# A change to a kernel

A Trainium2 kernel in raw Bass. Each change is traced through the code before it is run; then its result is given, and at the end why.

## The inputs

From the reference program:

~~~python
kernel_name = 'mk_vit_tower_cls_d1_tok_img1024_r4_e984e3'
~~~

The reference program's inputs, by name, type and shape:

~~~text
x: float32 [32, 3, 96, 96]
cls_tok: float32 [1, 1, 256]
L0_tok_W: float32 [256, 768]
L0_tok_b: float32 [256]
L0_tok_class_token: float32 [1, 1, 256]
L0_tok_pos_embedding: float32 [1, 37, 256]
L0_attn_wq_lat: float32 [256, 64]
L0_attn_wk_lat: float32 [256, 64]
L0_attn_wv_lat: float32 [256, 64]
L0_attn_wq_heads: float32 [64, 256]
L0_attn_wk_heads: float32 [64, 256]
L0_attn_wv_heads: float32 [64, 256]
L0_attn_w_proj: float32 [256, 256]
L0_attn_b_proj: float32 [256]
L0_ffn_Win: float32 [256, 64]
L0_ffn_bin_: float32 [64]
L0_ffn_W1: float32 [64, 16]
L0_ffn_b1: float32 [64, 16]
L0_ffn_W2: float32 [64, 16]
L0_ffn_b2: float32 [64]
L0_ffn_Wout: float32 [64, 256]
L0_ffn_bout: float32 [256]
~~~

## The kernel

This version passes the check below. Parts that the changes do not touch are left out, as marked.

~~~python
from contextlib import ExitStack
import concourse.bass as bass
from concourse import mybir
F32 = mybir.dt.float32
BF16 = mybir.dt.bfloat16
ALU = mybir.AluOpType
ACT = mybir.ActivationFunctionType
AX_X = mybir.AxisListType.X
IMAGES = 32
PATCH = 16
GRID = 6
NP = GRID * GRID
T = NP + 2
D = 256
DC = D // 128
# ... lines 16 to 19 left out
HD = D // HEADS
STRIPS = HEADS // 2
# ... lines 22 to 27 stand in the diff
HALF = QT // 2
S3 = 3
CH = [(0, 3), (3, 3), (6, 2)]
# ... lines 31 to 33 left out
def build(nc, xT, wT, posT, tokb, clsT, pos0T, wq_lat, wk_lat, wv_lat, wq_heads, wk_heads, wv_heads,
          w_proj, b_proj, Win, bin_, W1, b1, W2, b2, Wout, bout, ident_c, causal_c, parity_c, block_c, out):
    with ExitStack() as ctx:
        def sb(name, shape, dt=F32):
            return ctx.enter_context(nc.sbuf_tensor(name, shape, dt))
        def ps(name, shape):
            return ctx.enter_context(nc.psum_tensor(name, shape, F32))
        def sem(name):
            return ctx.enter_context(nc.semaphore(name))
        ident = sb("ident", [128, 128])
# ... lines 44 to 53 left out
        wlat = sb("wlat", [128, DC, 3 * LAT])
# ... lines 55 to 61 stand in the diff
        fb1 = sb("fb1", [128, INNER])
        fw2 = sb("fw2", [128, INNER])
        fb2 = sb("fb2", [128, 1])
        neg_b1 = sb("neg_b1", [128, INNER])
# ... lines 66 to 78 stand in the diff
        xn = sb("xn", [HALF, 2, D])
        xnT = sb("xnT", [128, DC, QT])
        lat_qk = sb("lat_qk", [128, QT])
        lat_v = sb("lat_v", [LAT, QB, S3, T])
        Qm = sb("Qm", [128, DC, QB, 2, T])
        Kt = sb("Kt", [128, DC, QB, T])
        Vc = sb("Vc", [S3 * T, QB, D])
        Vbd = sb("Vbd", [S3 * T, QB, STRIPS, 2, VW])
        smax = sb("smax", [HALF, ROWS, QB * DC])
        P = sb("P", [HALF, QB, STRIPS, T])
        PT = sb("PT", [S3 * T, QB, len(CH), 2 * T])
# ... lines 90 to 98 stand in the diff
        xn2 = sb("xn2", [HALF, 2, D])
        xn2T = sb("xn2T", [128, DC, QT])
        s = sb("s", [128, HALF])
# ... lines 102 to 133 stand in the diff
        lat_done, lat_kept = sem("lat_done"), sem("lat_kept")
        V_done, V_copied, V_kept = sem("V_done"), sem("V_copied"), sem("V_kept")
        Q_done, Q_kept = sem("Q_done"), sem("Q_kept")
        K_done, K_kept = sem("K_done"), sem("K_kept")
        S_done, max_done, sub_done, exp_done = sem("S_done"), sem("max_done"), sem("sub_done"), sem("exp_done")
# ... lines 139 to 160 stand in the diff
            sp.dma_start(w_tok[:], wT).then_inc(w_tok_in, 16)
            sp.dma_start(posb[:], posT).then_inc(setup_in, 16)
            sp.dma_start(tok_bias[:], tokb).then_inc(setup_in, 16)
            sp.dma_start(cls2[:], clsT).then_inc(setup_in, 16)
# ... lines 165 to 185 stand in the diff
                rows = slice(64 * t, 64 * t + 64)
                pool.dma_start(wout[rows, :], Wout).then_inc(ffn_in, 16)
                pool.dma_start(fbin[rows, :], bin_.rearrange("(m a) -> m a", a=1)).then_inc(ffn_in, 16)
                pool.dma_start(fw1[rows, :], W1).then_inc(ffn_in, 16)
# ... lines 190 to 197 stand in the diff
            pool.wait_ge(heads_in, 16 * 7)
            for b in range(QB):
                pool.tensor_copy(Vbd[:, b, :, :, HD], block[:].unsqueeze(2).to_broadcast([S3 * T, STRIPS, 2]))\
                    .then_inc(set_pool, 1)
            pool.wait_ge(ffn_in, 16 * 14)
# ... lines 203 to 214 stand in the diff
                for i in range(2):
                    pool.wait_ge(V_copied, 2 * q + i + 1)
                    for b in (2 * i, 2 * i + 1):
                        last = pool.tensor_tensor(
                            Vbd[:, b, :, :, 0:HD], Vc[:, b, :].rearrange("p (s a d) -> p s a d", s=STRIPS, a=2),
# ... lines 220 to 247 stand in the diff
            act.dma_start(causal[:], causal_c).then_inc(heads_in, 16)
# ... lines 249 to 253 left out
            act.dma_start(wqk_heads[LAT:128, :], wk_heads).then_inc(heads_in, 16)
# ... lines 255 to 281 stand in the diff
                                   scale=parity[:, a:a + 1]).then_inc(Q_kept, 1)
                act.wait_ge(K_done, q + 1)
                act.activation(Kt[:].rearrange("p c b t -> p (c b t)"), k_ps, ACT.Copy).then_inc(K_kept, 1)
            def exponentials(q):
                for r in range(ROWS):
                    act.wait_ge(sub_done, ROWS * q + r + 1)
# ... lines 288 to 294 stand in the diff
                    act.activation(PT[:, 2 * i:2 * i + 2, :, :], PT_ps[i], ACT.Copy).then_inc(PT_kept, 1)
            def keep_yT(q):
                act.wait_ge(yT_done, q + 1)
                for u in range(2):
                    act.activation(yT[:].rearrange("p c (t u) n -> p c t u n", u=2)[:, :, :, u, :],
                                   yT_ps[u], ACT.Copy).then_inc(yT_kept, 1)
# ... lines 301 to 324 stand in the diff
            dve.memset(rsum[:], 1.0).then_inc(set_dve, 1)
            dve.wait_ge(setup_in, 16 * 4)
            for c in range(DC):
                dve.tensor_scalar(posb[:, c, :], posb[:, c, :], tok_bias[:, c:c + 1], None, ALU.add).then_inc(set_dve, 1)
            for b in range(QB):
                dve.tensor_copy(hT[:, :, b, 0], cls2[:, :, 0]).then_inc(set_dve, 1)
                dve.tensor_tensor(hT[:, :, b, 1], cls2[:, :, 1], pos0[:], ALU.add).then_inc(set_dve, 1)
            dve.wait_ge(heads_in, 16 * 7)
            dve.tensor_copy(ident_bf[:], ident[0:HALF, 0:HALF]).then_inc(set_dve, 1)
            dve.tensor_copy(causal_bf[:], causal[:].unsqueeze(1).to_broadcast([HALF, QB * DC, T])).then_inc(set_dve, 1)
            dve.wait_ge(psum_clear, 1)
# ... lines 336 to 379 stand in the diff
                    for u in range(2):
# ... lines 381 to 387 stand in the diff
                    dve.tensor_tensor(y[:, t, :].rearrange("p (s a d) -> p s a d", s=STRIPS, a=2),
# ... lines 389 to 450 stand in the diff
        @blk.tensor
        def _(pe):
            mm = pe.matmul
            pe.wait_ge(heads_in, 16 * 7)
# ... lines 455 to 464 stand in the diff
                                  start=(k == 0), stop=(k == KC - 1))
# ... lines 466 to 477 stand in the diff
                        last = pe.transpose(xnT_ps[:, c, t * HALF:(t + 1) * HALF], xn[:, t, c * 128:(c + 1) * 128],
                                            ident[0:HALF, 0:HALF])
# ... lines 480 to 486 stand in the diff
                    last = mm(lv_ps.rearrange("p b t -> p (b t)"), wlat[:, c, 2 * LAT:3 * LAT], xnT[:, c, :],
                              start=(c == 0), stop=(c == DC - 1))
# ... lines 489 to 502 stand in the diff
                last.then_inc(Q_done, 1)
                for c in range(DC):
                    last = mm(k_ps[:, c * QT:(c + 1) * QT], wqk_heads[LAT:128, c * 128:(c + 1) * 128],
                              lat_qk[LAT:128, :], start=True, stop=True)
                last.then_inc(K_done, 1)
# ... lines 508 to 514 stand in the diff
                for n in range(QB * DC):
                    b, c = divmod(n, DC)
                    for r in range(ROWS):
                        strip = slice(32 * r, 32 * r + 32)
                        last = mm(scores[:, r, n, :], Qm[strip, c, b, :, :].rearrange("p a t -> p (a t)"),
                                  Kt[strip, c, b, :], start=False, stop=(n == QB * DC - 1), skip_group_check=True)
                        if n == QB * DC - 1:
# ... lines 522 to 530 stand in the diff
                            last = pe.transpose(PT_ps[i][0:n * T, b, j, :],
# ... lines 532 to 541 stand in the diff
                        for a in range(2):
                            for u in range(2):
                                b = 2 * t + u
                                last = mm(y_ps[t][64 * u:64 * u + T, s0:s0 + n, a, :],
                                          PT[0:n * T, b, j, a * T:(a + 1) * T], Vbd[0:n * T, b, s0:s0 + n, a, :],
                                          start=True, stop=True)
                    last.then_inc(y_done, 1)
            def y_transposes(q):
                pe.wait_ge(y_made, 2 * q + 2)
                pe.nop(nofuse=True)
                for t in range(2):
                    for c in range(DC):
                        for u in range(2):
# ... lines 555 to 624 stand in the diff
    from concourse.bass_utils import run_bass_kernel_spmd as run
    a = {k: np.ascontiguousarray(v) for k, v in inputs.items()}
    def halves(v):
        return v.reshape(DC, 128, -1).transpose(1, 0, 2)
    x = a["x"].reshape(NQ, QB, 3, GRID, PATCH, GRID, PATCH).transpose(0, 2, 4, 6, 1, 3, 5)
    x = x.reshape(NQ, KC, 128, QB * NP).transpose(0, 2, 1, 3).reshape(NQ, 128, KC * QB * NP)
    key, row = np.arange(T), np.arange(HALF) % T
    arrays = {
# ... lines 633 to 635 left out
        "tokb": halves(a["L0_tok_b"][:, None])[:, :, 0],
        "clsT": halves(np.concatenate([a["cls_tok"][0], a["L0_tok_class_token"][0]]).T),
        "pos0T": halves(a["L0_tok_pos_embedding"][0, :1].T)[:, :, 0],
    }
    for name in ("wq_lat", "wk_lat", "wv_lat", "wq_heads", "wk_heads", "wv_heads", "w_proj", "b_proj"):
# ... lines 641 to 646 stand in the diff
    arrays["block_c"] = (np.arange(S3 * T)[:, None] // T == np.arange(STRIPS)[None, :] % S3).astype(np.float32)
    nc = bacc.Bacc("TRN2", target_bir_lowering=False, num_devices=1)
    feed, aps = {}, []
    for name, v in arrays.items():
# ... lines 651 to 657 stand in the diff
~~~

## The check

Each version is built for the chip and then run in the instruction-level simulator with its race detector on. The run must end, and the outputs must be finite and agree with the reference within bounds. A version can fail by a data race, a semaphore race, a deadlock, NaN or inf, wrong values, a read of memory that it has not written, or a refusal by the build. The simulator fills memory that was never written with NaN and refuses most reads of bytes that still belong to an earlier tile.

## Change 1, to the kernel above

~~~diff
--- before.py
+++ after.py
@@ -22,6 +22,7 @@
 ROWS = 4
 M = 64
 INNER = 16
+ACT_INNER = 10
 QB = 4
 NQ = IMAGES // QB
 QT = QB * T
@@ -55,7 +56,7 @@
         wqk_heads = sb("wqk_heads", [128, D])
         wvh = sb("wvh", [LAT, D])
         wproj = sb("wproj", [128, DC, D])
-        bproj = sb("bproj", [HALF, D])
+        bproj = sb("bproj", [128, DC])
         win = sb("win", [128, DC, M])
         fbin = sb("fbin", [128, 1])
         fw1 = sb("fw1", [128, INNER])
@@ -66,13 +67,12 @@
         w2b1 = sb("w2b1", [128, INNER])
         gconst = sb("gconst", [128, 2])
         wout = sb("wout", [128, D])
-        boutb = sb("boutb", [HALF, D])
+        boutb = sb("boutb", [128, DC])
         minus_half = sb("minus_half", [HALF, 2])
         x_sb = sb("x_sb", [128, KC, QB * NP])
         hT = sb("hT", [128, DC, QB, T])
-        h = sb("h", [HALF, 2, D])
-        hb = sb("hb", [HALF, 2, D])
-        stats1 = sb("stats1", [HALF, 2, 6])
+        h_bias = sb("h_bias", [128, NQ, DC, QT])
+        st1 = sb("st1", [HALF, 2, 6])
         mv1 = sb("mv1", [HALF, 2, 2])
         ve1 = sb("ve1", [HALF, 2])
         rstd1 = sb("rstd1", [HALF, 2])
@@ -90,9 +90,9 @@
         rsum = sb("rsum", [64 + T, 2, STRIPS * 2])
         y = sb("y", [64 + T, 2, D])
         yT = sb("yT", [128, DC, QB, T])
-        h2 = sb("h2", [HALF, 2, D])
-        h2b = sb("h2b", [HALF, 2, D])
-        stats2 = sb("stats2", [HALF, 2, 6])
+        h2T = sb("h2T", [128, DC, QT])
+        h2_bias = sb("h2_bias", [128, NQ, DC, QT])
+        st2 = sb("st2", [HALF, 2, 6])
         mv2 = sb("mv2", [HALF, 2, 2])
         ve2 = sb("ve2", [HALF, 2])
         rstd2 = sb("rstd2", [HALF, 2])
@@ -102,32 +102,33 @@
         hid = sb("hid", [128, INNER, HALF])
         hidw = sb("hidw", [128, INNER + 1, HALF])
         g = sb("g", [128, HALF])
-        o = sb("o", [HALF, 2, D])
+        o = sb("o", [128, DC, 2, HALF])
         bank = ps("bank", [128, 8, 512])
         scores = bank[0:HALF, 0:ROWS, 0:QB * DC * T].rearrange("p r (n k) -> p r n k", k=T)
-        q_ps = bank[:, 0, 0:DC * QT]
-        k_ps = bank[:, 1, 0:DC * QT]
-        v_ps = [bank[0:S3 * T, 2 + i, :].rearrange("p (b d) -> p b d", b=2) for i in range(2)]
         hT_ps = bank[:, 4, 0:DC * QB * NP].rearrange("p (c n) -> p c n", c=DC)
-        PT_ps = [bank[0:S3 * T, 5 + i, 0:2 * len(CH) * 2 * T].rearrange("p (b j n) -> p b j n", b=2, j=len(CH))
+        xn2T_ps = bank[:, 5, 0:DC * QT].rearrange("p (c n) -> p c n", c=DC)
+        o_ps = [bank[:, 6 + t, 0:DC * HALF].rearrange("p (c n) -> p c n", c=DC) for t in range(2)]
+        PT_ps = [bank[0:S3 * T, i, 0:2 * len(CH) * 2 * T].rearrange("p (b j n) -> p b j n", b=2, j=len(CH))
                  for i in range(2)]
-        h_ps = bank[0:HALF, 7, :].rearrange("p (t d) -> p t d", t=2)
+        h_ps = bank[0:HALF, 2, :].rearrange("p (t d) -> p t d", t=2)
+        s_ps = bank[:, 3, 0:HALF]
         y_ps = [bank[0:64 + T, 4 + t, 0:STRIPS * 2 * VW].rearrange("p (s a v) -> p s a v", s=STRIPS, a=2)
                 for t in range(2)]
-        xnT_ps = bank[:, 6, 0:DC * QT].rearrange("p (c n) -> p c n", c=DC)
+        v_ps = [bank[0:S3 * T, 6 + i, :].rearrange("p (b d) -> p b d", b=2) for i in range(2)]
+        yT_ps = [bank[:, u, 0:DC * 2 * T].rearrange("p (c t n) -> p c t n", c=DC, t=2) for u in range(2)]
+        xnT_ps = bank[:, 3, 0:DC * QT].rearrange("p (c n) -> p c n", c=DC)
+        q_ps = bank[:, 4, 0:DC * QT]
+        k_ps = bank[:, 5, 0:DC * QT]
+        proj_ps = bank[:, 6, 0:DC * QT].rearrange("p (c n) -> p c n", c=DC)
         lqk_ps = bank[:, 7, 0:QT]
         lv_ps = bank[0:LAT, 7, QT:2 * QT].rearrange("p (b t) -> p b t", b=QB)
-        yT_ps = [bank[:, 4 + u, 0:DC * 2 * T].rearrange("p (c t n) -> p c t n", c=DC, t=2) for u in range(2)]
-        o_ps = [bank[0:HALF, 6 + t, 0:D] for t in range(2)]
-        proj_ps = bank[0:HALF, 4, :].rearrange("p (t d) -> p t d", t=2)
-        xn2T_ps = bank[:, 5, 0:DC * QT].rearrange("p (c n) -> p c n", c=DC)
-        s_ps = bank[:, 6, 0:HALF]
+        h2_ps = bank[0:HALF, 5, :].rearrange("p (t d) -> p t d", t=2)
         w_tok_in, setup_in, heads_in, proj_in, ffn_in = (
             sem("w_tok_in"), sem("setup_in"), sem("heads_in"), sem("proj_in"), sem("ffn_in"))
         x_in = sem("x_in")
         psum_clear, set_dve, set_pool = sem("psum_clear"), sem("set_dve"), sem("set_pool")
         hT_done, hT_kept = sem("hT_done"), sem("hT_kept")
-        h_done, h_kept = sem("h_done"), sem("h_kept")
+        h_done = sem("h_done")
         st1_done, mv1_done, ve1_done, rstd1_done, xn_made = (
             sem("st1_done"), sem("mv1_done"), sem("ve1_done"), sem("rstd1_done"), sem("xn_made"))
         xnT_done, xnT_kept = sem("xnT_done"), sem("xnT_kept")
@@ -139,22 +140,27 @@
         PT_done, PT_kept = sem("PT_done"), sem("PT_kept")
         y_done, rsum_done, y_made = sem("y_done"), sem("rsum_done"), sem("y_made")
         yT_done, yT_kept = sem("yT_done"), sem("yT_kept")
-        proj_done, h2_made = sem("proj_done"), sem("h2_made")
-        hb_made, h2b_made = sem("hb_made"), sem("h2b_made")
+        proj_done, h2T_made, h2_done = sem("proj_done"), sem("h2T_made"), sem("h2_done")
+        h_bias_made, h2_bias_made = sem("h_bias_made"), sem("h2_bias_made")
         st2_done, mv2_done, ve2_done, rstd2_done, xn2_made = (
             sem("st2_done"), sem("mv2_done"), sem("ve2_done"), sem("rstd2_done"), sem("xn2_made"))
         xn2T_done, xn2T_kept = sem("xn2T_done"), sem("xn2T_kept")
         s_done, s_kept = sem("s_done"), sem("s_kept")
-        hid_made, hidw_made, g_made = sem("hid_made"), sem("hidw_made"), sem("g_made")
+        act_hid, dve_hid = sem("act_hid"), sem("dve_hid")
+        hidw_made, g_made = sem("hidw_made"), sem("g_made")
         o_done, o_made, o_out = sem("o_done"), sem("o_made"), sem("o_out")
+        o_free = sem("o_free")
         x_v = xT.rearrange("q p n -> q p n")
-        out_v = out.rearrange("(q i) t d -> q (i t) d", i=QB).rearrange("q (a r) d -> q r a d", a=2)
         blk = ctx.enter_context(nc.Block())
+        def again(n):
+            return not isinstance(n, int) or n >= 1
         def steps(eng, step):
-            step(0, first=True)
-            with eng.Fori(1, NQ - 1) as i:
-                step(i)
-            step(NQ - 1, last=True)
+            step(0, lambda n: 0 <= n < NQ)
+            step(1, lambda n: 0 <= n < NQ)
+            with eng.Fori(2, NQ - 2) as q:
+                step(q, lambda n: True)
+            step(NQ - 2, lambda n: 0 <= n < NQ)
+            step(NQ - 1, lambda n: 0 <= n < NQ)
         @blk.sync
         def _(sp):
             sp.dma_start(x_sb[:].rearrange("p k n -> p (k n)"), x_v[0]).then_inc(x_in, 16)
@@ -165,21 +171,26 @@
             sp.dma_start(pos0[:], pos0T).then_inc(setup_in, 16)
             sp.dma_start(wproj[:], w_proj.rearrange("(c p) n -> p c n", p=128)).then_inc(proj_in, 16)
             sp.dma_start(win[:], Win.rearrange("(c p) n -> p c n", p=128)).then_inc(proj_in, 16)
+            sp.sem_inc(o_free, 1)
             def load(q):
                 sp.wait_ge(hT_done, q)
                 sp.dma_start(x_sb[:].rearrange("p k n -> p (k n)"),
                              x_v[bass.ds(q, 1)].rearrange("a p n -> (a p) n")).then_inc(x_in, 16)
             def store(q):
                 sp.wait_ge(o_made, q + 1)
-                sp.dma_start(out_v[bass.ds(q, 1)].rearrange("a r t d -> (a r) t d"), o[:]).then_inc(o_out, 16)
-            def step(i, first=False, last=False):
-                if not last:
-                    load(i + 1)
-                if not first:
-                    store(i - 1)
+                sp.dma_start(out[bass.ds(q, 1)].rearrange("a p n -> (a p) n"),
+                             o[:].rearrange("p c t n -> p (c t n)")).then_inc(o_out, 16)
+                sp.wait_ge(o_out, 16 * (q + 1))
+                sp.sem_inc(o_free, 1)
+            def step(q, have):
+                if have(q + 2):
+                    load(q + 2)
+                if have(q - 2):
+                    store(q - 2)
+            load(1)
             steps(sp, step)
+            store(NQ - 2)
             store(NQ - 1)
-            sp.wait_ge(o_out, 16 * NQ)
         @blk.gpsimd
         def _(pool):
             for t in range(2):
@@ -190,8 +201,8 @@
                 pool.dma_start(fb1[rows, :], b1).then_inc(ffn_in, 16)
                 pool.dma_start(fw2[rows, :], W2).then_inc(ffn_in, 16)
                 pool.dma_start(fb2[rows, :], b2.rearrange("(m a) -> m a", a=1)).then_inc(ffn_in, 16)
-            pool.dma_start(bproj[:], b_proj.rearrange("(a n) -> a n", a=1).broadcast_to([HALF, D])).then_inc(ffn_in, 16)
-            pool.dma_start(boutb[:], bout.rearrange("(a n) -> a n", a=1).broadcast_to([HALF, D])).then_inc(ffn_in, 16)
+            pool.dma_start(bproj[:], b_proj).then_inc(ffn_in, 16)
+            pool.dma_start(boutb[:], bout).then_inc(ffn_in, 16)
             pool.memset(minus_half[:], -0.5).then_inc(set_pool, 1)
             pool.memset(Vbd[:], 0.0).then_inc(set_pool, 1)
             pool.wait_ge(set_pool, 2)
@@ -203,12 +214,18 @@
             def rstd(ve, r, ready, done, n):
                 pool.wait_ge(ready, n + 1)
                 pool.tensor_tensor(r[:], ve[:], minus_half[:], ALU.pow).then_inc(done, 1)
-            def weigh_hidden(q):
-                pool.wait_ge(hid_made, q + 1)
-                if not isinstance(q, int) or q >= 1:
-                    pool.wait_ge(g_made, q)
-                pool.tensor_tensor(hidw[:, 0:INNER, :], hid[:],
-                                   fw2[:].unsqueeze(2).to_broadcast([128, INNER, HALF]), ALU.mult).then_inc(hidw_made, 1)
+            def weigh_hidden(q, part):
+                rows = slice(0, ACT_INNER // 2) if part == 0 else slice(ACT_INNER // 2, INNER)
+                if part == 0:
+                    pool.wait_ge(act_hid, 2 * q + 1)
+                    if again(q):
+                        pool.wait_ge(g_made, q)
+                else:
+                    pool.wait_ge(act_hid, 2 * q + 2)
+                    pool.wait_ge(dve_hid, q + 1)
+                n = rows.stop - rows.start
+                pool.tensor_tensor(hidw[:, rows, :], hid[:, rows, :],
+                                   fw2[:, rows].unsqueeze(2).to_broadcast([128, n, HALF]), ALU.mult).then_inc(hidw_made, 1)
             def spread_v(q, first_quad=False):
                 if not first_quad:
                     pool.wait_ge(y_done, 2 * q)
@@ -220,28 +237,34 @@
                             block[:].unsqueeze(2).unsqueeze(3).to_broadcast([S3 * T, STRIPS, 2, HD]), ALU.mult)
                 last.then_inc(V_kept, 1)
             def add_bproj(q):
-                pool.wait_ge(h_kept, q + 1)
-                pool.tensor_tensor(hb[:], h[:], bproj[:].unsqueeze(1).to_broadcast([HALF, 2, D]), ALU.add).then_inc(hb_made, 1)
-            rstd(ve1, rstd1, ve1_done, rstd1_done, 0)
+                pool.wait_ge(hT_kept, q + 1)
+                pool.tensor_tensor(h_bias[:, bass.ds(q, 1), :, :].rearrange("p a c n -> p (a c) n"),
+                                   hT[:].rearrange("p c b t -> p c (b t)"),
+                                   bproj[:].unsqueeze(2).to_broadcast([128, DC, QT]), ALU.add).then_inc(h_bias_made, 1)
+            def add_bout(q):
+                pool.wait_ge(h2T_made, q + 1)
+                pool.tensor_tensor(h2_bias[:, bass.ds(q, 1), :, :].rearrange("p a c n -> p (a c) n"), h2T[:],
+                                   boutb[:].unsqueeze(2).to_broadcast([128, DC, QT]), ALU.add).then_inc(h2_bias_made, 1)
+            def norm1(q):
+                rstd(ve1, rstd1, ve1_done, rstd1_done, q)
+                add_bproj(q)
+            norm1(0)
             spread_v(0, first_quad=True)
-            add_bproj(0)
-            def step(i, first=False, last=False):
-                if not last:
-                    rstd(ve1, rstd1, ve1_done, rstd1_done, i + 1)
-                if not first:
-                    weigh_hidden(i - 1)
-                if not last:
-                    spread_v(i + 1)
-                rstd(ve2, rstd2, ve2_done, rstd2_done, i)
-                pool.wait_ge(h2_made, i + 1)
-                if not last:
-                    add_bproj(i + 1)
-                if not first:
-                    pool.wait_ge(o_made, i)
-                pool.tensor_tensor(h2b[:], h2[:], boutb[:].unsqueeze(1).to_broadcast([HALF, 2, D]), ALU.add)\
-                    .then_inc(h2b_made, 1)
+            norm1(1)
+            def step(q, have):
+                if have(q + 2):
+                    norm1(q + 2)
+                if have(q - 1):
+                    weigh_hidden(q - 1, 0)
+                if have(q + 1):
+                    spread_v(q + 1)
+                if have(q - 1):
+                    weigh_hidden(q - 1, 1)
+                rstd(ve2, rstd2, ve2_done, rstd2_done, q)
+                add_bout(q)
             steps(pool, step)
-            weigh_hidden(NQ - 1)
+            weigh_hidden(NQ - 1, 0)
+            weigh_hidden(NQ - 1, 1)
         @blk.scalar
         def _(act):
             act.dma_start(ident[:], ident_c).then_inc(heads_in, 16)
@@ -255,27 +278,25 @@
             act.dma_start(wvh[:], wv_heads).then_inc(heads_in, 16)
             act.wait_ge(heads_in, 16 * 7)
             act.wait_ge(psum_clear, 1)
-            def keep_h(q):
-                act.wait_ge(h_done, q + 1)
-                if not isinstance(q, int) or q >= 1:
-                    act.wait_ge(hb_made, q)
-                    act.wait_ge(xn_made, 2 * q)
-                act.activation(h[:], h_ps, ACT.Copy).then_inc(h_kept, 1)
             def keep_xnT(q):
                 act.wait_ge(xnT_done, q + 1)
                 act.activation(xnT[:], xnT_ps, ACT.Copy).then_inc(xnT_kept, 1)
             def keep_lat(q):
                 act.wait_ge(lat_done, q + 1)
+                if again(q):
+                    act.wait_ge(K_done, q)
                 act.activation(lat_qk[:], lqk_ps, ACT.Copy).then_inc(lat_kept, 1)
                 act.activation(lat_v[:], lv_ps.unsqueeze(2).to_broadcast([LAT, QB, S3, T]), ACT.Copy).then_inc(lat_kept, 1)
             def copy_v(q):
-                if not isinstance(q, int) or q >= 1:
+                if again(q):
                     act.wait_ge(V_kept, q)
                 for i in range(2):
                     act.wait_ge(V_done, 2 * q + i + 1)
                     act.activation(Vc[:, 2 * i:2 * i + 2, :], v_ps[i], ACT.Copy).then_inc(V_copied, 1)
             def keep_qk(q):
                 act.wait_ge(Q_done, q + 1)
+                if again(q):
+                    act.wait_ge(S_done, ROWS * q)
                 for a in range(2):
                     act.activation(Qm[:, :, :, a, :].rearrange("p c b t -> p (c b) t"),
                                    q_ps.rearrange("p (n t) -> p n t", t=T), ACT.Copy,
@@ -288,7 +309,7 @@
                     Pr = P[:].rearrange("p b (c r) k -> p b c r k", r=ROWS)[:, :, :, r, :]
                     act.activation(Pr, Pr, ACT.Exp, scale=SCALE).then_inc(exp_done, 1)
             def keep_PT(q):
-                if not isinstance(q, int) or q >= 1:
+                if again(q):
                     act.wait_ge(y_done, 2 * q)
                 for i in range(2):
                     act.wait_ge(PT_done, 2 * q + i + 1)
@@ -301,24 +322,44 @@
             def keep_xn2T(q):
                 act.wait_ge(xn2T_done, q + 1)
                 act.activation(xn2T[:], xn2T_ps, ACT.Copy).then_inc(xn2T_kept, 1)
-            keep_h(0)
+            def hidden(q, part):
+                if part == 0:
+                    act.wait_ge(s_kept, q + 1)
+                    if again(q):
+                        act.wait_ge(hidw_made, 2 * q)
+                for k in range(ACT_INNER // 2 * part, ACT_INNER // 2 * (part + 1)):
+                    last = act.activation(hid[:, k, :], s[:], ACT.Relu, bias=fb1[:, k:k + 1],
+                                          scale=fw1[:, k:k + 1])
+                last.then_inc(act_hid, 1)
             keep_xnT(0)
             keep_lat(0)
             copy_v(0)
             keep_qk(0)
-            def step(i, first=False, last=False):
-                exponentials(i)
-                keep_PT(i)
-                if not last:
-                    keep_h(i + 1)
-                    keep_xnT(i + 1)
-                    keep_lat(i + 1)
-                keep_yT(i)
-                if not last:
-                    copy_v(i + 1)
-                    keep_qk(i + 1)
-                keep_xn2T(i)
+            keep_xnT(1)
+            keep_lat(1)
+            act.wait_ge(ffn_in, 16 * 14)
+            def step(q, have):
+                exponentials(q)
+                if have(q - 1):
+                    keep_xn2T(q - 1)
+                keep_PT(q)
+                if have(q - 1):
+                    hidden(q - 1, 0)
+                if have(q + 1):
+                    copy_v(q + 1)
+                keep_yT(q)
+                if have(q + 2):
+                    keep_xnT(q + 2)
+                if have(q + 1):
+                    keep_qk(q + 1)
+                if have(q - 1):
+                    hidden(q - 1, 1)
+                if have(q + 2):
+                    keep_lat(q + 2)
             steps(act, step)
+            keep_xn2T(NQ - 1)
+            hidden(NQ - 1, 0)
+            hidden(NQ - 1, 1)
         @blk.vector
         def _(dve):
             dve.memset(bank[:], 0.0).then_inc(psum_clear, 1)
@@ -336,44 +377,57 @@
             dve.wait_ge(set_dve, 3 + 2 * QB + 2)
             def keep_hT(q):
                 dve.wait_ge(hT_done, q + 1)
-                if not isinstance(q, int) or q >= 1:
+                if again(q):
                     dve.wait_ge(h_done, q)
-                dve.tensor_tensor(hT[:].rearrange("p c b t -> p c b t")[:, 0, :, 2:T],
+                    dve.wait_ge(h_bias_made, q)
+                dve.tensor_tensor(hT[:, 0, :, 2:T],
                                   hT_ps[:, 0, :].rearrange("p (b n) -> p b n", b=QB),
                                   posb[:, 0, :].unsqueeze(1).to_broadcast([128, QB, NP]), ALU.add)
                 dve.tensor_tensor(hT[:, 1, :, 2:T],
                                   hT_ps[:, 1, :].rearrange("p (b n) -> p b n", b=QB),
                                   posb[:, 1, :].unsqueeze(1).to_broadcast([128, QB, NP]), ALU.add).then_inc(hT_kept, 1)
-            def norm(src, stats, mv, ve, r, dst, st_done, mv_done, ve_done, r_done, made, n, kept, free):
-                dve.wait_ge(kept, n + 1)
-                for t in range(2):
-                    dve.bn_stats(stats[:, t, :], src[:, t, :]).then_inc(st_done, 1)
+            def stats(src, st, mv, ve, st_done, mv_done, ve_done, n, ready):
+                dve.wait_ge(ready, n + 1)
+                for t in range(2):
+                    dve.bn_stats(st[:, t, :], src[:, t, :]).then_inc(st_done, 1)
                 dve.wait_ge(st_done, 2 * n + 2)
                 dve.nop(nofuse=True)
                 for t in range(2):
-                    dve.bn_aggr(mv[:, t, :], stats[:, t, :]).then_inc(mv_done, 1)
+                    dve.bn_aggr(mv[:, t, :], st[:, t, :]).then_inc(mv_done, 1)
                 dve.wait_ge(mv_done, 2 * n + 2)
                 dve.tensor_scalar(ve[:], mv[:, :, 1], EPS, None, ALU.add).then_inc(ve_done, 1)
+            def normalize(src, mv, r, dst, r_done, made, n, free):
                 dve.wait_ge(r_done, n + 1)
-                if not isinstance(n, int) or n >= 1:
+                if again(n):
                     dve.wait_ge(free, n)
                 for t in range(2):
                     dve.tensor_scalar(dst[:, t, :], src[:, t, :], mv[:, t, 0:1], r[:, t:t + 1],
                                       ALU.subtract, ALU.mult).then_inc(made, 1)
-            def norm1(q):
-                norm(h, stats1, mv1, ve1, rstd1, xn, st1_done, mv1_done, ve1_done, rstd1_done, xn_made, q, h_kept, xnT_done)
+            def stats1(q):
+                stats(h_ps, st1, mv1, ve1, st1_done, mv1_done, ve1_done, q, h_done)
+            def normalize1(q):
+                normalize(h_ps, mv1, rstd1, xn, rstd1_done, xn_made, q, xnT_done)
+            def stats2(q):
+                stats(h2_ps, st2, mv2, ve2, st2_done, mv2_done, ve2_done, q, h2_done)
+            def normalize2(q):
+                normalize(h2_ps, mv2, rstd2, xn2, rstd2_done, xn2_made, q, xn2T_done)
             def softmax(q):
-                if not isinstance(q, int) or q >= 1:
+                if again(q):
                     dve.wait_ge(PT_done, 2 * q)
-                for r in range(ROWS):
+                def row_max(r):
                     dve.wait_ge(S_done, ROWS * q + r + 1)
                     dve.tensor_reduce(smax[:, r, :], scores[:, r, :, :], AX_X, ALU.max).then_inc(max_done, 1)
-                for r in range(ROWS):
+                def subtract(r):
                     dve.wait_ge(max_done, ROWS * q + r + 1)
                     dve.tensor_tensor(P[:].rearrange("p b (c r) k -> p b c r k", r=ROWS)[:, :, :, r, :],
                                       scores[:, r, :, :].rearrange("p (b c) k -> p b c k", b=QB),
                                       smax[:, r, :].rearrange("p (b c) -> p b c", b=QB).unsqueeze(3)
                                       .to_broadcast([HALF, QB, DC, T]), ALU.subtract).then_inc(sub_done, 1)
+                row_max(0)
+                for r in range(1, ROWS):
+                    row_max(r)
+                    subtract(r - 1)
+                subtract(ROWS - 1)
             def weighted_values(q):
                 for t in range(2):
                     dve.wait_ge(y_done, 2 * q + t + 1)
@@ -381,7 +435,7 @@
                         rows = slice(64 * u, 64 * u + T)
                         last = dve.reciprocal(rsum[rows, t, :].rearrange("p (s a) -> p s a", a=2), y_ps[t][rows, :, :, HD])
                     last.then_inc(rsum_done, 1)
-                if not isinstance(q, int) or q >= 1:
+                if again(q):
                     dve.wait_ge(yT_done, q)
                 for t in range(2):
                     dve.wait_ge(rsum_done, 2 * q + t + 1)
@@ -389,62 +443,77 @@
                                       y_ps[t][:, :, :, 0:HD],
                                       rsum[:, t, :].rearrange("p (s a) -> p s a", a=2).unsqueeze(3)
                                       .to_broadcast([64 + T, STRIPS, 2, HD]), ALU.mult).then_inc(y_made, 1)
-            def residual_norm2(q):
+            def residual2(q):
                 dve.wait_ge(proj_done, q + 1)
-                dve.wait_ge(hb_made, q + 1)
-                if not isinstance(q, int) or q >= 1:
-                    dve.wait_ge(h2b_made, q)
-                dve.tensor_tensor(h2[:], proj_ps, hb[:], ALU.add).then_inc(h2_made, 1)
-                norm(h2, stats2, mv2, ve2, rstd2, xn2, st2_done, mv2_done, ve2_done, rstd2_done, xn2_made, q,
-                     h2_made, xn2T_done)
+                dve.wait_ge(h_bias_made, q + 1)
+                if again(q):
+                    dve.wait_ge(h2_done, q)
+                    dve.wait_ge(h2_bias_made, q)
+                dve.tensor_tensor(h2T[:], proj_ps, h_bias[:, bass.ds(q, 1), :, :].rearrange("p a c n -> p (a c) n"),
+                                  ALU.add).then_inc(h2T_made, 1)
+            def keep_s(q):
+                dve.wait_ge(s_done, q + 1)
+                if again(q):
+                    dve.wait_ge(hidw_made, 2 * q)
+                dve.tensor_scalar(s[:], s_ps, fbin[:, 0:1], None, ALU.add).then_inc(s_kept, 1)
             def hidden(q):
-                dve.wait_ge(s_done, q + 1)
-                dve.tensor_scalar(s[:], s_ps, fbin[:, 0:1], None, ALU.add).then_inc(s_kept, 1)
                 dve.wait_ge(s_kept, q + 1)
-                if not isinstance(q, int) or q >= 1:
-                    dve.wait_ge(hidw_made, q)
-                for k in range(INNER):
+                for k in range(ACT_INNER, INNER):
                     last = dve.tensor_scalar(hid[:, k, :], s[:], fw1[:, k:k + 1], neg_b1[:, k:k + 1], ALU.mult, ALU.max)
-                last.then_inc(hid_made, 1)
+                last.then_inc(dve_hid, 1)
             def sum_hidden(q):
-                dve.wait_ge(hidw_made, q + 1)
-                if not isinstance(q, int) or q >= 1:
+                dve.wait_ge(hidw_made, 2 * q + 2)
+                if again(q):
                     dve.wait_ge(o_done, q)
                 dve.tensor_reduce(g[:], hidw[:].rearrange("p k n -> p n k"), AX_X, ALU.add).then_inc(g_made, 1)
             def result(q):
                 dve.wait_ge(o_done, q + 1)
-                dve.wait_ge(h2b_made, q + 1)
-                if not isinstance(q, int) or q >= 1:
-                    dve.wait_ge(o_out, 16 * q)
-                for t in range(2):
-                    last = dve.tensor_tensor(o[:, t, :], o_ps[t], h2b[:, t, :], ALU.add)
+                dve.wait_ge(h2_bias_made, q + 1)
+                dve.wait_ge(o_free, q + 1)
+                for t in range(2):
+                    last = dve.tensor_tensor(
+                        o[:, :, t, :], o_ps[t],
+                        h2_bias[:, bass.ds(q, 1), :, t * HALF:(t + 1) * HALF].rearrange("p a c n -> p (a c) n"), ALU.add)
                 last.then_inc(o_made, 1)
-            keep_hT(0)
+            def norm1(q):
+                keep_hT(q)
+                stats1(q)
+                normalize1(q)
             norm1(0)
+            norm1(1)
             dve.wait_ge(ffn_in, 16 * 14)
             dve.tensor_scalar(neg_b1[:], fb1[:], -1.0, None, ALU.mult).then_inc(set_dve, 1)
             dve.tensor_tensor(w2b1[:], fw2[:], fb1[:], ALU.mult).then_inc(set_dve, 1)
             dve.wait_ge(set_dve, 3 + 2 * QB + 4)
-            dve.tensor_reduce(gconst[:, 0:1], w2b1[:], AX_X, ALU.add).then_inc(set_dve, 1)
+            dve.tensor_reduce(gconst[:, 0:1], w2b1[:, ACT_INNER:], AX_X, ALU.add).then_inc(set_dve, 1)
             dve.wait_ge(set_dve, 3 + 2 * QB + 5)
             dve.tensor_tensor(gconst[:, 1:2], gconst[:, 0:1], fb2[:], ALU.add).then_inc(set_dve, 1)
             dve.wait_ge(set_dve, 3 + 2 * QB + 6)
             dve.tensor_copy(hidw[:, INNER, :], gconst[:, 1:2].to_broadcast([128, HALF])).then_inc(set_dve, 1)
             dve.wait_ge(set_dve, 3 + 2 * QB + 7)
-            def step(i, first=False, last=False):
-                softmax(i)
-                if not last:
-                    keep_hT(i + 1)
-                if not first:
-                    hidden(i - 1)
-                if not last:
-                    norm1(i + 1)
-                weighted_values(i)
-                if not first:
-                    sum_hidden(i - 1)
-                    result(i - 1)
-                residual_norm2(i)
+            def step(q, have):
+                softmax(q)
+                if have(q + 2):
+                    keep_hT(q + 2)
+                if have(q - 2):
+                    result(q - 2)
+                if have(q - 1):
+                    keep_s(q - 1)
+                if have(q + 2):
+                    stats1(q + 2)
+                weighted_values(q)
+                if have(q + 2):
+                    normalize1(q + 2)
+                if have(q - 1):
+                    hidden(q - 1)
+                residual2(q)
+                stats2(q)
+                if have(q - 1):
+                    sum_hidden(q - 1)
+                normalize2(q)
             steps(dve, step)
+            result(NQ - 2)
+            keep_s(NQ - 1)
             hidden(NQ - 1)
             sum_hidden(NQ - 1)
             result(NQ - 1)
@@ -455,10 +524,10 @@
             pe.wait_ge(w_tok_in, 16 * 4)
             pe.wait_ge(psum_clear, 1)
             pe.wait_ge(set_dve, 3 + 2 * QB + 2)
-            def patches(q):
+            def patches(q, first=False):
                 pe.wait_ge(x_in, 16 * (q + 1))
-                if not isinstance(q, int) or q >= 2:
-                    pe.wait_ge(h2_made, q - 1)
+                if not first:
+                    pe.wait_ge(Q_kept, 2 * (q - 1))
                 for c in range(DC):
                     for k in range(KC):
                         last = mm(hT_ps[:, c, :], w_tok[:, k, c * 128:(c + 1) * 128], x_sb[:, k, :],
@@ -466,12 +535,16 @@
                 last.then_inc(hT_done, 1)
             def token_major(q):
                 pe.wait_ge(hT_kept, q + 1)
+                if again(q):
+                    pe.wait_ge(xn_made, 2 * q)
                 for t in range(2):
                     for c in range(DC):
                         last = pe.transpose(h_ps[:, t, c * 128:(c + 1) * 128],
                                             hT[:, c, 2 * t:2 * t + 2, :].rearrange("p b t -> p (b t)"), ident[:])
                 last.then_inc(h_done, 1)
             def xn_transposes(q):
+                if not isinstance(q, int) or q >= 3:
+                    pe.wait_ge(s_kept, q - 2)
                 for t in range(2):
                     pe.wait_ge(xn_made, 2 * q + t + 1)
                     for c in range(DC):
@@ -480,7 +553,8 @@
                 last.then_inc(xnT_done, 1)
             def latents(q):
                 pe.wait_ge(xnT_kept, q + 1)
-                pe.wait_ge(h_kept, q + 1)
+                if again(q):
+                    pe.wait_ge(V_copied, 2 * q)
                 for c in range(DC):
                     mm(lqk_ps, wlat[:, c, 0:2 * LAT], xnT[:, c, :], start=(c == 0), stop=(c == DC - 1))
                 for c in range(DC):
@@ -489,14 +563,16 @@
                 last.then_inc(lat_done, 1)
             def values(q):
                 pe.wait_ge(lat_kept, 2 * q + 2)
-                if not isinstance(q, int) or q >= 1:
-                    pe.wait_ge(sub_done, ROWS * q)
+                if not isinstance(q, int) or q >= 3:
+                    pe.wait_ge(o_made, q - 2)
                 for i in range(2):
                     for b in range(2):
                         last = mm(v_ps[i][:, b, :], lat_v[:, 2 * i + b, :, :].rearrange("p s t -> p (s t)"), wvh[:],
                                   start=True, stop=True)
                     last.then_inc(V_done, 1)
             def queries_keys(q):
+                if again(q):
+                    pe.wait_ge(y_made, 2 * q)
                 for c in range(DC):
                     last = mm(q_ps[:, c * QT:(c + 1) * QT], wqk_heads[0:LAT, c * 128:(c + 1) * 128],
                               lat_qk[0:LAT, :], start=True, stop=True)
@@ -508,7 +584,12 @@
             def all_scores(q):
                 pe.wait_ge(Q_kept, 2 * q + 2)
                 pe.wait_ge(K_kept, q + 1)
-                pe.wait_ge(V_copied, 2 * q + 2)
+                if again(q):
+                    pe.wait_ge(yT_kept, 2 * q)
+                if not isinstance(q, int) or q + 1 < NQ:
+                    pe.wait_ge(xnT_kept, q + 2)
+                else:
+                    pe.wait_ge(s_kept, q - 1)
                 for r in range(ROWS):
                     mm(scores[:, r, :, :].rearrange("p n k -> p (n k)"), ident_bf[:],
                        causal_bf[:].rearrange("p n k -> p (n k)"), start=True, stop=False, skip_group_check=True)
@@ -522,9 +603,6 @@
                             last.then_inc(S_done, 1)
             def p_transposes(q):
                 pe.wait_ge(exp_done, ROWS * (q + 1))
-                if not isinstance(q, int) or q >= 1:
-                    pe.wait_ge(xn2T_kept, q)
-                    pe.wait_ge(s_kept, q)
                 for i in range(2):
                     for b in range(2):
                         for j, (s0, n) in enumerate(CH):
@@ -532,10 +610,12 @@
                                                 P[:, 2 * i + b, s0:s0 + n, :].rearrange("p s k -> p (s k)"),
                                                 ident[0:HALF, 0:HALF])
                     last.then_inc(PT_done, 1)
-            def attend(q):
+            def attend(q, has_h, has_xn2):
                 pe.wait_ge(V_kept, q + 1)
-                if not isinstance(q, int) or q < NQ - 1:
-                    pe.wait_ge(hT_kept, q + 2)
+                if has_h:
+                    pe.wait_ge(hT_kept, q + 3)
+                if has_xn2:
+                    pe.wait_ge(xn2T_kept, q)
                 for t in range(2):
                     pe.wait_ge(PT_kept, 2 * q + 2)
                     for j, (s0, n) in enumerate(CH):
@@ -555,70 +635,97 @@
                             last = pe.transpose(yT_ps[u][:, c, t, :], y[64 * u:64 * u + T, t, c * 128:(c + 1) * 128],
                                                 ident[64 * u:64 * u + T, 64 * u:64 * u + T])
                 last.then_inc(yT_done, 1)
-            def project(q):
+            def project(q, has_v):
                 pe.wait_ge(yT_kept, 2 * q + 2)
-                if isinstance(q, int) and q == 0:
-                    pe.wait_ge(proj_in, 16 * 2)
-                    pe.wait_ge(ffn_in, 16 * 14)
+                if has_v:
+                    pe.wait_ge(V_copied, 2 * q + 4)
+                elif isinstance(q, int):
+                    pe.wait_ge(o_made, q - 1)
+                for c in range(DC):
+                    for k in range(DC):
+                        last = mm(proj_ps[:, c, :], wproj[:, k, c * 128:(c + 1) * 128],
+                                  yT[:, k, :, :].rearrange("p b t -> p (b t)"), start=(k == 0), stop=(k == DC - 1))
+                last.then_inc(proj_done, 1)
+            def h2_transposes(q, has_k):
+                pe.wait_ge(h2T_made, q + 1)
+                if has_k:
+                    pe.wait_ge(K_kept, q + 2)
                 for t in range(2):
                     for c in range(DC):
-                        last = mm(proj_ps[:, t, :], yT[:, c, 2 * t:2 * t + 2, :].rearrange("p b t -> p (b t)"),
-                                  wproj[:, c, :], start=(c == 0), stop=(c == DC - 1))
-                last.then_inc(proj_done, 1)
+                        last = pe.transpose(h2_ps[:, t, c * 128:(c + 1) * 128], h2T[:, c, t * HALF:(t + 1) * HALF], ident[:])
+                last.then_inc(h2_done, 1)
             def xn2_transposes(q):
-                for t in range(2):
-                    pe.wait_ge(xn2_made, 2 * q + t + 1)
+                pe.wait_ge(xn2_made, 2 * q + 2)
+                for t in range(2):
                     for c in range(DC):
                         last = pe.transpose(xn2T_ps[:, c, t * HALF:(t + 1) * HALF], xn2[:, t, c * 128:(c + 1) * 128],
                                             ident[0:HALF, 0:HALF])
                 last.then_inc(xn2T_done, 1)
             def ffn_in_product(q):
                 pe.wait_ge(xn2T_kept, q + 1)
-                if not isinstance(q, int) or q >= 1:
-                    pe.wait_ge(o_made, q)
                 for c in range(DC):
                     for t in range(2):
                         last = mm(s_ps[64 * t:64 * t + M, :], win[:, c, :], xn2T[:, c, t * HALF:(t + 1) * HALF],
                                   start=(c == 0), stop=(c == DC - 1))
                 last.then_inc(s_done, 1)
-            def ffn_out_product(q, last_quad=False):
+            def ffn_out_product(q, has_lat, has_proj):
                 pe.wait_ge(g_made, q + 1)
-                if last_quad:
-                    pe.wait_ge(s_kept, q + 1)
-                for t in range(2):
-                    last = mm(o_ps[t], g[64 * t:64 * t + M, :], wout[64 * t:64 * t + M, :], start=True, stop=True)
+                if has_proj:
+                    pe.wait_ge(h2T_made, q + 2)
+                if has_lat:
+                    pe.wait_ge(lat_kept, 2 * q + 8)
+                for t in range(2):
+                    for c in range(DC):
+                        last = mm(o_ps[t][:, c, :], wout[64 * t:64 * t + M, c * 128:(c + 1) * 128],
+                                  g[64 * t:64 * t + M, :], start=True, stop=True)
                 last.then_inc(o_done, 1)
-            patches(0)
+            patches(0, first=True)
             token_major(0)
             xn_transposes(0)
             latents(0)
+            pe.wait_ge(hT_kept, 1)
+            patches(1, first=True)
             values(0)
+            token_major(1)
+            pe.wait_ge(hT_kept, 2)
             queries_keys(0)
+            xn_transposes(1)
+            latents(1)
             all_scores(0)
-            def step(i, first=False, last=False):
-                if not last:
-                    patches(i + 1)
-                p_transposes(i)
-                if not last:
-                    token_major(i + 1)
-                attend(i)
-                if not last:
-                    xn_transposes(i + 1)
-                    latents(i + 1)
-                y_transposes(i)
-                if not last:
-                    values(i + 1)
-                if not first:
-                    ffn_out_product(i - 1)
-                if not last:
-                    queries_keys(i + 1)
-                project(i)
-                if not last:
-                    all_scores(i + 1)
-                xn2_transposes(i)
-                ffn_in_product(i)
+            pe.wait_ge(proj_in, 16 * 2)
+            pe.wait_ge(ffn_in, 16 * 14)
+            def step(q, have):
+                if have(q + 2):
+                    patches(q + 2)
+                if have(q - 1):
+                    xn2_transposes(q - 1)
+                if have(q - 2):
+                    ffn_out_product(q - 2, has_lat=have(q + 1), has_proj=True)
+                p_transposes(q)
+                if have(q + 2):
+                    token_major(q + 2)
+                if have(q - 1):
+                    ffn_in_product(q - 1)
+                attend(q, has_h=have(q + 2), has_xn2=have(q - 1))
+                if have(q + 1):
+                    values(q + 1)
+                y_transposes(q)
+                if have(q + 2):
+                    xn_transposes(q + 2)
+                if have(q + 1):
+                    queries_keys(q + 1)
+                project(q, has_v=have(q + 1))
+                if have(q + 2):
+                    latents(q + 2)
+                h2_transposes(q, has_k=have(q + 1))
+                if have(q + 1):
+                    all_scores(q + 1)
             steps(pe, step)
-            ffn_out_product(NQ - 1, last_quad=True)
+            xn2_transposes(NQ - 1)
+            ffn_out_product(NQ - 2, has_lat=False, has_proj=True)
+            ffn_in_product(NQ - 1)
+            pe.wait_ge(o_made, NQ - 1)
+            ffn_out_product(NQ - 1, has_lat=False, has_proj=False)
 def kernel(**inputs):
     import numpy as np
     import concourse.bacc as bacc
@@ -641,6 +748,8 @@
         arrays[name] = a["L0_attn_" + name]
     for name in ("Win", "bin_", "W1", "b1", "W2", "b2", "Wout", "bout"):
         arrays[name] = a["L0_ffn_" + name]
+    for name in ("b_proj", "bout"):
+        arrays[name] = halves(arrays[name][:, None])[:, :, 0]
     arrays["ident_c"] = np.eye(128, dtype=np.float32)
     arrays["causal_c"] = np.where(key[None, :] > row[:, None], np.float32(-1e30), np.float32(0))
     arrays["parity_c"] = (np.arange(128)[:, None] // HD % 2 == np.arange(2)[None, :]).astype(np.float32)
@@ -651,7 +760,8 @@
         v = np.ascontiguousarray(v)
         feed["in_" + name] = v
         aps.append(nc.dram_tensor("in_" + name, v.shape, F32, kind="ExternalInput").ap())
-    out = nc.dram_tensor("out", (IMAGES, T, D), F32, kind="ExternalOutput").ap()
+    out = nc.dram_tensor("out", (NQ, 128, DC * QT), F32, kind="ExternalOutput").ap()
     build(nc, *aps, out)
     r = run(nc, [feed], core_ids=[0])
-    return r.results[0]["out"]
+    o = r.results[0]["out"].reshape(NQ, 128, DC, QB, T).transpose(0, 3, 4, 2, 1)
+    return np.ascontiguousarray(o.reshape(IMAGES, T, D))
~~~

### Trace

1. Hunks in order.
 - Constants: `ACT_INNER = 10`.
 - Buffers: `bproj`, `boutb` become [128, DC]; `h`, `hb`, `h2`, `h2b` go; `h_bias`, `h2_bias` [128, NQ, DC, QT], `h2T`, feature-major `o` arrive.
 - PSUM map: scores 0-3; PT and yT 0,1; h 2; s and xnT 3; hT, y0, q 4; xn2T, y1, k, h2 5; o0, v0, proj 6; o1, v1, lqk, lv 7.
 - Semaphores: `h_kept`, `hb_made`, `h2_made`, `h2b_made`, `hid_made` go; `h_bias_made`, `h2_bias_made`, `h2T_made`, `h2_done`, `act_hid`, `dve_hid`, `o_free` arrive.
 - `steps`: trips 0, 1, a loop over 2..5, then 6, 7 (NQ = 8).
 - SP: load two quads ahead, store two behind. Pool: `norm1`, `weigh_hidden` in two parts. ACT: `hidden`. DVE and PE: new order. Host: biases and output reshaped.

2. Space. QT = 152, so each bias history is 8*2*152*4 = 9728 B. Four 2048 B buffers go, so growth is near 14 KB. The visible tensors are a few KB each, far below 208 KiB.

3. Banks 0 and 1. `p_transposes(q)` waits `exp_done` 4(q+1), after every subtract. `y_transposes` follows `PT_kept` 2q+2 in `attend`. Are yT reads over before scores(q+1)? `pe.wait_ge(yT_kept, 2 * q)` with argument q+1 gives 2q+2, which closes it.

4. Bank 2. `token_major(q+2)` comes after `p_transposes(q)`, so scores(q) are consumed. Its data is read twice by DVE, last in `normalize1`. `xn_transposes(q+2)` waits `xn_made`, and `all_scores(q+1)` is issued later. In the prologue `token_major(1)` waits `xn_made` 2.

5. Bank 3. `ffn_in_product(q-1)` in step q, then `xn_transposes(q+2)` waits `s_kept` q: step 1 has argument 3 and waits 1, exactly quad 0. `all_scores(q+1)` waits `xnT_kept` q+3; in step 5 that is 8, all quads. Step 6 calls `all_scores(7)`: 7+1 < 8 is false, so `s_kept` 6 is awaited, covering `ffn_in_product(5)`. Quad 7's s product waits `xn2T_kept` 8, which follows `normalize2(7)` on DVE, after `hidden(6)` waited for `s_kept` 7.

6. Bank 4. `patches(q+2)` waits `Q_kept` 2(q+1): the newest q_ps is quad q. `attend(q)` waits `hT_kept` q+3; steps 6 and 7 have no patches, and q_ps was already awaited by `all_scores`. `queries_keys(q+1)` waits `y_made` 2q+2. In the prologue, `pe.wait_ge(hT_kept, 2)` stands before `queries_keys(0)`.

7. Bank 5, four tenants per step. h2(q-1) to xn2T(q-1): `xn2_made` 2q, set after the last read of `h2_ps`. xn2T to y1: `xn2T_kept` q. y1 to k: `y_made`. k to h2: `K_kept` q+2. Step 7 omits the k wait, but `y_transposes(7)` awaited `y_made` 16. Each handover has a wait.

8. Bank 6. `ffn_out_product(q-2)` waits `h2T_made` q, covering proj(q-1). `values(q+1)` waits `o_made` q-1 from step 2. Step 1's `values(2)` lacks it: is proj(0) still being read? `h2_transposes(0)` waited `h2T_made` 1 in step 0. `project(q)` waits `V_copied` 2q+4; step 7 waits `o_made` 6, covering o(5).

9. Bank 7. `ffn_out_product(q-2)` waits `lat_kept` 2q+4, latents up to q+1. In step 7 this is dropped; the last tenant is values(7), and `project(6)` awaited `V_copied` 16. `latents(q+2)` waits `V_copied` 2q+4. Tail: `ffn_out_product(7)` has an explicit `o_made` 7.

10. TensorE row tiles. The Trainium skill's PSUM page warns that different row tiles writing one bank collide. t = 0 and 1 in the output product use rows 0-63 and 64-127 but banks 6 and 7. q and k use banks 4 and 5; yT's u uses banks 0 and 1. The s product differs in output quadrants and shares full row height.

11. Accumulation flags. proj and patches finish c = 0 before `start` for c = 1, so clearing bits for the bank cannot spoil an open group. The s groups for t interleave on separate quadrants.

12. Removed waits on SBUF. `lat_qk` and `lat_v`: new `K_done` q wait, with values issued before keys. `Qm`, `Kt`: `S_done` 4q. `xnT`: the next transposes come after the previous latents on PE, whose matmuls complete in order. `hT`: `h_done` and `h_bias_made`. `h2T`: `h2_done` and `h2_bias_made`. The histories have one slot per quad, so `add_bproj(q+2)` touches another slot than `residual2(q)` reads.

13. Hidden layer. ACT writes k = 0..4 then 5..9, DVE 10..15. Pool part 0 multiplies rows 0..4 after `act_hid` 2q+1; part 1 takes 5..15 after `act_hid` 2q+2 and `dve_hid` q+1. Is `s` overwritten while ACT reads it? `keep_s(q)` waits `hidw_made` 2q, which follows both ACT parts. The same wait frees `hid` for both writers. `hidw` is freed by `g_made` q. ACT's Relu includes b1, so the correction must cover only DVE's share: `w2b1[:, ACT_INNER:]` does.

14. Deadlock, prologue. Pool does `norm1(0)`, `spread_v(0)`, `norm1(1)`. DVE `keep_hT(1)` needs `h_bias_made` 1 and `hT_done` 2; load(1) waits `hT_done` 1 only. PE `values(0)` precedes `token_major(1)`, so ACT can copy V and Pool reaches `norm1(1)`. ACT's `keep_lat(1)` needs `K_done` 1, issued before `latents(1)`. No cycle.

15. Deadlock, middle trip q = 3. DVE `keep_hT(5)` needs `patches(5)` with `x_in` 96; SP's load(5) waits `hT_done` 5, already reached. `result(1)` needs o(1), whose inputs `g_made` 2 and `lat_kept` 10 come from step 2. `keep_s(2)` needs `keep_xn2T(2)`, directly after exponentials. Pool's `norm1(5)` needs `stats1(5)`; then part 0, `spread_v(4)`, part 1 needs ACT's second half, which follows `keep_qk(4)`, dependent only on `y_made` 8. `sum_hidden(2)` and `normalize2(3)` follow. Everything advances.

16. Stores. `o_free` is 1 at start; each store adds one after its `o_out` wait. `result(5)` in step 7 needs 6: store(4) ran in SP step 6. `result(7)` needs 8, after store(6). store(7) waits 128, ending the run.

17. Values and shapes. `proj_ps[:, c, :]` is wproj^T yT by input chunk k; `o` flattened as c, t, n matches DC, QB, T, and `transpose(0, 3, 4, 2, 1)` restores it. `halves(arrays[name][:, None])[:, :, 0]` is (128, 2), matching `bproj`. Reassigning a dictionary key keeps its order. PSUM is read only by ACT and DVE, one PSUM tensor input each; Pool operands are SBUF.

18. Stale rows. `weighted_values` reads y_ps rows 38-63, and `keep_PT` reads rows 76-113 for the short chunk. Those bytes were zeroed by `dve.memset(bank[:], 0.0)` or hold finite earlier products, and the matmuls leave them out.

19. Weighing. The riskiest access is `ffn_out_product` and `values` sharing banks 6 and 7 with proj and latents; `h2T_made`, `lat_kept` 2q+4 and `o_made` close it. No fault was found; the remaining doubt is the builder's handling of register-indexed `bass.ds` operands on compute engines. The forecast is a pass.

Verdict before the run: it passes the check (chance of passing: 85 in 100).

### Result

The version passed the check.

## Why change 1 passed

A near version read memory that it had not written, or went out of bounds:

~~~text
RuntimeError: Attempt to read data for sbuf tensor hid (id: 64) accessed memory that's partially uninitialized
~~~

From that version to this one:

~~~diff
--- before.py
+++ after.py
@@ -216,5 +216,5 @@
                 pool.tensor_tensor(r[:], ve[:], minus_half[:], ALU.pow).then_inc(done, 1)
             def weigh_hidden(q, part):
-                rows = slice(0, INNER // 2) if part == 0 else slice(INNER // 2, INNER)
+                rows = slice(0, ACT_INNER // 2) if part == 0 else slice(ACT_INNER // 2, INNER)
                 if part == 0:
                     pool.wait_ge(act_hid, 2 * q + 1)
@@ -224,5 +224,5 @@
                     pool.wait_ge(act_hid, 2 * q + 2)
                     pool.wait_ge(dve_hid, q + 1)
-                n = INNER // 2
+                n = rows.stop - rows.start
                 pool.tensor_tensor(hidw[:, rows, :], hid[:, rows, :],
                                    fw2[:, rows].unsqueeze(2).to_broadcast([128, n, HALF]), ALU.mult).then_inc(hidw_made, 1)
~~~

The place that could most easily have broken is the hidden layer's three-way split. ACT writes `hid` rows 0..4, then 5..9. DVE writes rows 10..15. Pool's part 0 waits `act_hid` 2q+1, which promises only rows 0..4. It therefore reads only `slice(0, ACT_INNER // 2)`, five rows. Part 1 waits `act_hid` 2q+2 and `dve_hid` q+1, so rows 5..15 are complete, and `n = rows.stop - rows.start` gives the matching count of 11.

The near version kept `slice(0, INNER // 2)`, so part 0 read rows 0..7 behind the wait that covers 0..4. For quad 0, rows 5..7 need not have been written yet. The message names `hid` as partially uninitialized, which fits that read; it does not name the instruction, but `weigh_hidden` on Pool is the only reader of `hid`, and the two versions differ only in its lines. Later quads would risk taking the previous quad's rows there (not run). The rule is from the code: a consumer's slice must lie inside what its waits promise. The message shows that the simulator enforces it for unwritten bytes.

The rearranged PSUM banks also keep a wait at each change of tenant, such as `h2T_made`, `lat_kept` and `o_made` for banks 6 and 7.

On a chip. No chip run of this version is shown, and a pass in the simulator leaves that open.

The trace in hindsight. Step 13 decided it: it matched Pool's rows to the counts of `act_hid` and `dve_hid`. Step 2 is false: "growth is near 14 KB". The histories add 19456 B and `h2T` 1216 B; the four old buffers free 8192 B, the two bias tiles 2032 B and `o` 832 B, so growth is 9616 B. Step 15 is false in "dependent only on `y_made` 8": `keep_qk(4)` also waits `S_done` 16, and PE issues `xn_transposes(5)`, which needs `xn_made` 12, before `queries_keys(4)`. `S_done` 16 comes from `all_scores(3)` in step 2, and `xn_made` 12 from `normalize1(5)`, which DVE issues before `hidden(2)`, so there is still no cycle. Step 19's doubt about `bass.ds` operands on compute engines is settled for the build and the simulator.

To carry over. When a produced tile is split among engines and its consumer is split too, check that each consumer slice, with its broadcast count, lies inside the rows promised by the semaphore values it waits for.
